# A change to a kernel

A Trainium2 kernel in raw Bass. Each change is traced through the code before it is run; then its result is given, and at the end why.

## The inputs

From the reference program:

~~~python
kernel_name = 'mk_seq_preln_d1_jaxref_r4_89ed1e'
_drawn_inputs = setup_inputs
def setup_inputs(seed: int=0):
    np.random.seed(seed)
    _w = jnp.asarray
    def _L0_attn_setup():
        import jax, jax.numpy as jnp
        import numpy as np
        ALPHA = 1.2
        A = 1.0
        BANDWIDTH = 1.0
        D_INTRINSIC = 2
        SPHERE_RADIUS = 1.0
        NUM_HEADS = 16
        HIDDEN = 256
        HEAD_DIM = HIDDEN // NUM_HEADS
        EPS = 1e-07
        def _l2norm(t):
            n = jnp.sqrt(jnp.sum(t * t, axis=-1, keepdims=True))
            return t / jnp.maximum(n, 1e-12)
        key = jax.random.key(seed)
        k1, k2, k3, k4, k5 = jax.random.split(key, 5)
        B, S = (2, 512)
        scale = 0.02
        return {'x': jax.random.normal(k1, (B, S, HIDDEN), dtype=jnp.float32), 'w_qkv': jax.random.normal(k2, (3 * HIDDEN, HIDDEN), dtype=jnp.float32) * scale, 'b_qkv': jnp.zeros((3 * HIDDEN,), dtype=jnp.float32), 'w_out': jax.random.normal(k3, (HIDDEN, HIDDEN), dtype=jnp.float32) * scale, 'b_out': jnp.zeros((HIDDEN,), dtype=jnp.float32)}
    _L0_attn_in = _L0_attn_setup()
    def _L0_ffn_setup():
        import jax, jax.numpy as jnp
        import numpy as np
        TOP_K = 2
        key = jax.random.key(seed)
        ks = jax.random.split(key, 8)
        B, S, D = (2, 512, 256)
        N_r, N_s = (16, 2)
        u = jax.random.normal(ks[0], (B, S, D), dtype=jnp.float32)
        centroids = jax.random.normal(ks[1], (N_r, D), dtype=jnp.float32)
        expert_biases = jnp.zeros((N_r,), dtype=jnp.float32)
        Wr = jax.random.normal(ks[2], (N_r, D, D), dtype=jnp.float32) * (1.0 / np.sqrt(D))
        br = jax.random.normal(ks[3], (N_r, D), dtype=jnp.float32) * 0.01
        Ws = jax.random.normal(ks[4], (N_s, D, D), dtype=jnp.float32) * (1.0 / np.sqrt(D))
        bs = jax.random.normal(ks[5], (N_s, D), dtype=jnp.float32) * 0.01
        return {'u': u, 'centroids': centroids, 'expert_biases': expert_biases, 'Wr': Wr, 'br': br, 'Ws': Ws, 'bs': bs}
    _L0_ffn_in = _L0_ffn_setup()
    _d = {'L0_attn_x': _L0_attn_in['x'], 'L0_attn_w_qkv': _L0_attn_in['w_qkv'], 'L0_attn_b_qkv': _L0_attn_in['b_qkv'], 'L0_attn_w_out': _L0_attn_in['w_out'], 'L0_attn_b_out': _L0_attn_in['b_out'], 'L0_ffn_centroids': _L0_ffn_in['centroids'], 'L0_ffn_expert_biases': _L0_ffn_in['expert_biases'], 'L0_ffn_Wr': _L0_ffn_in['Wr'], 'L0_ffn_br': _L0_ffn_in['br'], 'L0_ffn_Ws': _L0_ffn_in['Ws'], 'L0_ffn_bs': _L0_ffn_in['bs']}
    _x0 = _d['L0_attn_x']
    _d['L0_attn_x'] = jax.random.normal(jax.random.fold_in(jax.random.key(seed), 1), (2, 2048, 256), dtype=_x0.dtype)
    del _x0
    return _d
def setup_inputs(seed=0):
    import zlib
    import numpy as np
    out = dict(_drawn_inputs(seed))
    spreads = {'L0_attn_b_qkv': (0.0, 0.1),
     'L0_attn_b_out': (0.0, 0.1),
     'L0_ffn_expert_biases': (0.0, 0.8)}
    factors = {'L0_attn_w_qkv': 8.0, 'L0_ffn_br': 8.0, 'L0_ffn_bs': 8.0}
    for name, (base, spread) in spreads.items():
        noise = np.random.default_rng([zlib.crc32(name.encode()), seed]).standard_normal(out[name].shape)
        drawn = base * np.exp(spread * noise) if base else spread * noise
        out[name] = jnp.asarray(drawn.astype(out[name].dtype))
    for name, factor in factors.items():
        out[name] = (out[name] * factor).astype(out[name].dtype)
    return out
~~~

## The kernel

This version passes the check below. Parts that the changes do not touch are left out, as marked.

~~~python
import concourse.bass as bass
from concourse import mybir
from contextlib import ExitStack
def pre_ln_arccos_attention_moe_kernel(nc, x, w_qkv, b_qkv, w_out, b_out, centroids, expert_biases,
                                       Wr, br, Ws, bs, out):
    fp32 = mybir.dt.float32
    bf16 = mybir.dt.bfloat16
    i32 = mybir.dt.int32
    ALU = mybir.AluOpType
    ACT = mybir.ActivationFunctionType
    AX = mybir.AxisListType
    B, S, D = x.shape
    P = 128
    HD = 16
    H = D // HD
    NH = B * H
    KT = S // P
    BT = KT // 2
    NB = 2 * NH
    KC = D // P
    NR = Wr.shape[0]
    NS = Ws.shape[0]
    G = 4
    NG = B * S // (G * P)
    GPB = NG // B
# ... lines 26 to 33 left out
    qk_parts = nc.dram_tensor("qk_parts", (2, 3, NH, HD, S), bf16, kind="Internal").ap()
    head_out = nc.dram_tensor("head_out", (NH, 4, 32, 512), fp32, kind="Internal").ap()
    row_scale = nc.dram_tensor("row_scale", (NH, 4, 512), fp32, kind="Internal").ap()
    v_park = nc.dram_tensor("v_park", (KT, P, D), fp32, kind="Internal").ap()
    NE = NR + 1
    NC = (NE + 1) // 2
    NX = NR + NS
    expert_w = nc.dram_tensor("expert_w", (NC, P, KC, 2 * D), fp32, kind="Internal").ap()
    ctx = ExitStack()
    with ctx:
# ... lines 44 to 50 left out
        V = sb("V", [P, NH, KT, HD], fp32)
# ... lines 52 to 57 left out
        NBIAS = 4 * D + NR
        bias3 = sb("bias3", [3, NBIAS], bf16)
        ones3 = sb("ones3", [3, P], bf16)
# ... lines 61 to 68 left out
        identb = sb("identb", [P, P], bf16)
# ... lines 70 to 73 left out
        def carve(dims, dt=fp32, parts=P):
# ... lines 75 to 80 left out
            assert at[0] <= 2 * BT * S
# ... lines 82 to 88 left out
        psum = pb("psum", [P, 8, 512], fp32)
# ... lines 90 to 92 left out
        w_t = late[:, 0:KC * 3 * D].rearrange("p (k n) -> p k n", k=KC)
# ... lines 94 to 162 left out
        assert TURNS == 2
        def real(k, j):
            return not isinstance(k, int) or 0 <= 2 * G * k + j < NT
        def weight_piece(i):
            bank = banks[i % 2]
            if i < 6:
                return w_t[:, :, i * P:(i + 1) * P], bank[:, 0:KC * P].rearrange("p (k n) -> p k n", k=KC)
# ... lines 170 to 198 left out
        def store_parts(sp, k, m):
            hold(sp, pt0_ok, (2 * k + m) * G + G)
            hold(sp, pt1_ok, (2 * k + m) * G + G)
            for c in range(4):
                for p in range(3):
                    dst = qk_parts[c // 2, p, bass.ds((k // (GPB // 2)) * H + c % 2 * 8, 8), :,
                                   bass.ds((k % (GPB // 2)) * 2 * GT + m * GT, GT)]
                    sp.dma_start(dst, parts_t[m][:, p * 4 + c, :]).then_inc(parts_out[m], 16)
        with nc.Block() as block:
            @block.gpsimd
            def _(pool):
# ... lines 210 to 215 left out
                nc.gpsimd.memset(identb[:, :], 0.0).then_inc(made, 1)
                nc.gpsimd.memset(ones3[:, :], 1.0).then_inc(made, 1)
# ... lines 218 to 222 left out
                for m in (ident, identb):
# ... lines 224 to 257 left out
            def _(sp):
# ... lines 259 to 262 left out
                for a, b, src in ((0, 3 * D, b_qkv), (3 * D, 4 * D, b_out), (4 * D, NBIAS, expert_biases)):
                    sp.dma_start(bias_row[:, a:b], src.rearrange("(a n) -> a n", a=1)).then_inc(b_in, 16)
                for dst, src in ((wo_nat, w_out.rearrange("(c p) d -> p c d", p=P)), (cen_nat, centroids),
                                 (be_rows[0:NR, :], br), (be_rows[NR:NX, :], bs)):
                    sp.dma_start(dst, src).then_inc(e_in, 16)
                sp.wait_ge(bias_ok, 5)
                for i in range(3):
                    sp.dma_start(bias3[i:i + 1, :], bias_part[i]).then_inc(b3_in, 16)
# ... lines 271 to 273 left out
            def _(act):
                for i in range(0, 8, 2):
                    act.wait_ge(w_ps, i + 1)
                    dst, src = weight_piece(i)
                    nc.scalar.activation(dst, src, ACT.Copy).then_inc(w_sb[0], 1)
# ... lines 279 to 327 left out
            def _(dve):
# ... lines 329 to 395 left out
                for i in range(1, 8, 2):
                    dve.wait_ge(w_ps, i + 1)
                    dst, src = weight_piece(i)
                    nc.vector.tensor_copy(dst, src).then_inc(w_sb[1], 1)
# ... lines 400 to 405 left out
            def _(pe):
                pe.wait_ge(made, 11 + NR)
                pe.wait_ge(w_in, 16)
                for i in range(8):
# ... lines 410 to 413 left out
                    for kc in range(KC):
# ... lines 415 to 417 left out
                        elif i == 6:
# ... lines 419 to 436 left out
                def project(k, j):
# ... lines 438 to 443 left out
                    for dst, a, b, done in ((ps_qk[j % 2], 0, 2 * D, qk_ps), (ps_v[j % 2], 2 * D, 3 * D, v_ps)):
                        for c in range(KC):
                            mm = nc.tensor.matmul(dst, xn_t[j // G][:, c, q:q + P], w_t[:, c, a:b],
                                                  start=(c == 0), stop=(c == KC - 1))
                        mm.then_inc(done, 1)
                def parts_rows(k, j):
                    t = 2 * G * k + j
                    pe.wait_ge(low_ok, t + 1)
                    for half, (ok, ps) in enumerate(((pt0_ok, pt0_ps), (pt1_ok, pt1_ps))):
                        wait(pe, ok, t)
                        for b in range(8 * half, 8 + 4 * half):
                            mm = nc.tensor.transpose(ps_pt[half][:, (b - 8 * half) * P:(b - 8 * half + 1) * P],
                                                     parts[j % 4][:, b // 4, b % 4 * P:(b % 4 + 1) * P],
                                                     identb[:, :])
                        mm.then_inc(ps, 1)
# ... lines 459 to 464 left out
                slots(pe, slot)
                pe.wait_ge(b3_in, 48)
        nc.disable_value_cache = True
        ps_sum = banks[0]
        CW = 1024
        PER = S // CW
        ps_cos = [psum[:, 1 + 2 * b:3 + 2 * b, :].rearrange("p a b -> p (a b)") for b in range(2)]
        first = KC * 3 * D
        tk_x = late[:, first:first + D]
        tk_xt = late[:, first + D:first + 2 * D].rearrange("p (k n) -> p k n", k=KC)
        tk_qk = late[:, first + 2 * D:first + 4 * D]
        tk_rest = late[:, first + 4 * D:first + 6 * D]
        tk_parts = late[:, first + 6 * D:first + 9 * D].bitcast(bf16).rearrange("p (a n) -> p a n", a=3)
        tk_rows = late[:, first + 6 * D:first + 9 * D].bitcast(bf16).rearrange("p (a n) -> p a n", a=12)
        tk_v = late[:, first + 9 * D:first + 10 * D]
        assert first + 10 * D == NH // 2 * KT * HD
        late_v = late.rearrange("p (t h d) -> p t h d", t=KT, h=H)
        ps_tv = banks[5]
        ps_tqk = banks[6]
        tk_in = sem("tk_in")
        tk_xn = sem("tk_xn")
        tk_xt_ps = sem("tk_xt_ps")
        tk_xt_ok = sem("tk_xt_ok")
        tk_ps = sem("tk_ps")
        tk_raw = sem("tk_raw")
        tk_sq = sem("tk_sq")
        tk_qn = sem("tk_qn")
        tk_split = sem("tk_split")
        tk_low = sem("tk_low")
        tk_pt_ps = sem("tk_pt_ps")
        tk_pt_ok = sem("tk_pt_ok")
        tk_v_out = sem("tk_v_out")
        tk_out = sem("tk_out")
        tk_step = sem("tk_step")
        v_in = sem("v_in")
        TOKENS = KT
        cos_ps = sem("cos_ps")
        cos_ok = sem("cos_ok")
        square_ok = sem("square_ok")
        first_act = sem("first_act")
        first_pool = sem("first_pool")
        first_log = sem("first_log")
        log_ok = sem("log_ok")
        half_ok = sem("half_ok")
        sums_ok = sem("sums_ok")
        atan_ok = sem("atan_ok")
        log2_ok = sem("log2_ok")
        score_ok = sem("score_ok")
        nc_ok = sem("nc_ok")
        vp_ok = sem("vp_ok")
        sum_ps = sem("sum_ps")
        sum_ok = sem("sum_ok")
        head_stored = sem("head_stored")
# ... lines 518 to 524 stand in the diff
        assert at[0] <= BT * S
        w_ring = [room[:, i * 1024:(i + 1) * 1024].rearrange("p (k n) -> p k n", k=KC) for i in range(3)]
        side_den, side_nrow, side_scl = (room[0:4 * H, i * 512:(i + 1) * 512] for i in range(3))
        side_raw = room[:, 3072:3584].rearrange("p (c n) -> p c n", c=KC)
        side_scale = room[:, 3584:4096].rearrange("p (c n) -> p c n", c=KC)
        side_u = room[:, 3584:4096].rearrange("p (a d) -> p a d", a=2)
        ps_side = banks[5:7]
        ps_misc = banks[7]
        e_nat = rows2
        e_other = u2_t[:, :, :, :].rearrange("p h c n -> p (h c n)").rearrange("p (k n) -> p k n", k=KC)
        e_t = e_other
        cut = [0]
        def small(*dims):
            n = 2
            for d in dims:
                n *= d
            v = small2[:, cut[0]:cut[0] + n]
            cut[0] += n
            return v.rearrange("p (a d) -> p a d", a=2) if dims else v
        s_stat, s_mean = small(6), small(2)
        s_log, s_inv, s_tmp = small(), small(), small()
        s_top, s_sum, s_max = small(), small(), small()
        s_exp, s_eq, s_first, s_left = small(NR), small(NR), small(NR), small(NR)
        NQ = 2 * H + 1
        tk_stat, tk_mean = small2[:, 0:6], small2[:, 6:8]
        tk_sum, tk_inv, tk_tmp = (small2[:, 8 + i * NQ:8 + (i + 1) * NQ] for i in range(3))
        MAGIC = float(0x5f3759df)
        CHUNKS = {2: (0, 4), 3: (4, NC)}
        def halves(m):
            return [(c, h) for c in range(*CHUNKS.get(m, (0, 0))) for h in range(2)]
        en_in = sem("en_in")
        en_sum = sem("en_sum")
        et_ps = sem("et_ps")
        et_ok = sem("et_ok")
        et_out = sem("et_out")
        side_sums = sem("side_sums")
        side_scl_ok = sem("side_scl_ok")
        side_scl_out = sem("side_scl_out")
        side_in = sem("side_in")
        side_attn = sem("side_attn")
        side_y = sem("side_y")
        side_var = sem("side_var")
        side_inv = sem("side_inv")
        side_u_ok = sem("side_u_ok")
        side_u_ps = sem("side_u_ps")
        side_ut = sem("side_ut")
        side_l_ps = sem("side_l_ps")
        side_log = sem("side_log")
        side_l_ok = sem("side_l_ok")
        side_exp = sem("side_exp")
        side_gate = sem("side_gate")
        side_g_ps = sem("side_g_ps")
        side_gt = sem("side_gt")
# ... lines 578 to 588 left out
        def summed(m, beside, piece):
            return beside == "tail" and m in (0, 3) and piece == 1
# ... lines 591 to 599 left out
        assert at[0] <= BT * S
# ... lines 601 to 665 left out
        assert NS == 2 and NR % 4 == 0 and WEIGHTS < SIDE and NR == TOKENS
        def periods(engine, emit):
            for m in range(4):
                emit(0, m, "weights" if m == 3 else "")
            with engine.Fori(1, WEIGHTS - 1) as k:
                for m in range(4):
                    emit(k, m, "weights")
            for m in range(4):
                emit(WEIGHTS - 1, m, "weights")
            with engine.Fori(WEIGHTS, SIDE) as k:
                for m in range(4):
                    emit(k, m, "")
            for m in range(4):
                emit(SIDE, m, "tail")
            with engine.Fori(SIDE + 1, LAST) as k:
                for m in range(4):
                    emit(k, m, "tail")
            for m in range(4):
                emit(LAST, m, "tail")
        def expert(k, m):
            return 0 if isinstance(k, int) and k == 0 else 4 * (k - 1) + m + 1
        def has(k, m):
            return not (isinstance(k, int) and 4 * k + m >= NB)
        def new_token(k, m):
            return not (isinstance(k, int) and (expert(k, m) >= TOKENS or (k == 0 and m < 3)))
        def old_token(k, m):
            return not (isinstance(k, int) and k == 0)
        def starts(k, m):
            return isinstance(k, int) and k == SIDE and m == 0
        def ends(k, m):
            return isinstance(k, int) and 4 * k + m == NB - 1
        with nc.Block() as block:
            @block.sync
            def _(sp):
                def side_chunk(k, c):
                    if c >= 3 or not isinstance(k, int) or k > SIDE:
                        hold(sp, side_e_ok, (k - SIDE) * 2 * NE + (4 * (c - 2) if c >= 3 else (-6, -2, 0)[c]))
                    wide = D if c == NC - 1 else 2 * D
                    sp.dma_start(w_ring[c % 3][:, :, 0:wide], expert_w[c, :, :, 0:wide]).then_inc(side_w[c % 3], 16)
                def side_rows(k):
                    t2 = k - SIDE
                    if not isinstance(k, int) or k > SIDE:
# ... lines 708 to 718 left out
                def side_before(k, m):
                    if m == 0 and isinstance(k, int) and k == SIDE:
                        sp.wait_ge(head_stored, H * 16)
                        sp.wait_ge(et_out, NE * 16)
                        for dst, r in ((side_den, HD), (side_nrow, HD + 1)):
                            sp.dma_start(dst, head_out[0:H, :, r, :].rearrange("h j s -> (h j) s")
# ... lines 725 to 740 left out
                def side_store(k):
                    hold(sp, side_e_ok, (k - SIDE + 1) * 2 * NE)
                    sp.dma_start(out_rows[bass.ds((k - SIDE) * 2 * P, 2 * P), :].rearrange(
# ... lines 744 to 750 left out
                def load_token(t):
                    sp.dma_start(tk_x, x_rows[bass.ds((KT + t) * P, P), :]).then_inc(tk_in, 16)
                def token_after(k, m):
                    t = expert(k, m)
                    if old_token(k, m):
                        hold(sp, tk_pt_ok, t * 2)
                        for c in range(4):
                            for p in range(3):
                                sp.dma_start(qk_parts[c // 2, p, H + c % 2 * 8:H + c % 2 * 8 + 8, :, bass.ds((t - 1) * P, P)],
                                             tk_rows[:, p * 4 + c, :]).then_inc(tk_out, 16)
                    if new_token(k, m):
# ... lines 762 to 769 left out
                def emit(k, m, beside):
                    n = 4 * k + m
                    if beside == "tail":
                        side_before(k, m)
                    if beside == "weights":
                        if isinstance(k, int) and k == 0:
                            for e, dst in enumerate((e_nat[:, :, :], e_other)):
                                sp.dma_start(dst, Ws[e].rearrange("(c p) d -> p c d", p=P)).then_inc(en_in, 16)
# ... lines 778 to 780 left out
                    if beside == "weights" and not old_token(k, m) and new_token(k, m):
                        load_token(0)
                    if ends(k, m):
# ... lines 784 to 787 left out
                        for dst, row in sum_rows:
                            for own, q in sum_halves:
                                sp.dma_start(dst[own:own + 4 * (H - 1), :],
# ... lines 791 to 804 left out
                    else:
# ... lines 806 to 809 left out
                        if ends(k, m):
                            for dst, row in sum_rows:
                                for own, q in sum_halves:
                                    sp.dma_start(dst[own + 4 * (H - 1):own + 4 * H, :], evac[row:P:32, q]).then_inc(t_sums, 16)
                            sp.dma_start(raw[P - HD:P, KC - 1, :], evac[0:HD, :]).then_inc(raw_in, 16)
                    if beside == "weights":
                        hold(sp, et_ok, expert(k, m) + 1)
                        if isinstance(k, int) and k == 0:
                            dst = expert_w[NC - 1, :, :, 0:D]
                        else:
                            dst = expert_w[bass.ds(2 * (k - 1) + m // 2, 1), :, :, m % 2 * D:(m % 2 + 1) * D].rearrange(
                                "o p k n -> (o p) k n")
                        sp.dma_start(dst, e_t).then_inc(et_out, 16)
                    if beside == "weights":
                        token_after(k, m)
                    if beside == "tail" and not ends(k, m):
# ... lines 826 to 834 left out
            def _(pe):
                def cosines(dst, m, i, q0, n):
                    buf = m // 2 % 2
                    keys = (m % 2 * BT + i) * P
                    return nc.tensor.matmul(dst, stacks[:, 1, buf, keys:keys + P],
                                            stacks[:, 0, buf, q0:q0 + n], start=True, stop=True)
                def pieces(m, i, first):
                    for j in range(PER):
                        wait(pe, cos_ok, first + j - 1)
                        for q in range(0, CW, 512):
                            mm = cosines(ps_cos[j % 2][:, q:q + 512], m, i, j * CW + q, 512)
                        mm.then_inc(cos_ps, 1)
# ... lines 847 to 850 left out
                def add(k, m, i):
                    piece = [a <= i < b for a, b in (LAST_PIECES if ends(k, m) else EXP_PIECES)].index(True)
                    pe.wait_ge(vp_ok, (4 * k + m) * len(EXP_PIECES) + piece + 1)
                    if m % 2 == 0 and i == 0:
                        wait(pe, sum_ok, 2 * k + m // 2)
                    for j in range(4):
                        mm = nc.tensor.matmul(ps_sum[32 * j:32 * j + 32, :], vp[:, i, :],
                                              X[:, m % 2, i, j * 512:(j + 1) * 512],
                                              start=(m % 2 == 0 and i == 0), stop=(m % 2 == 1 and i == BT - 1),
                                              tile_position=(0, 32 * j))
                    mm.then_inc(sum_ps, 1)
                def side_chunk(k, c, h):
                    if h == 0:
                        pe.wait_ge(side_w[c % 3], ((k - SIDE) * 3 + c // 3 + 1) * 16)
                    wide = D if c == NC - 1 else 2 * D
                    wait(pe, side_e_ok, (k - SIDE) * 2 * NE + (4 * c + 2 * h - 2 if c else h - 1))
                    dst = ps_side[h][:, 0:wide]
                    for kc in range(KC):
                        mm = nc.tensor.matmul(dst, u2_t[:, h, kc, :], w_ring[c % 3][:, kc, 0:wide],
                                              start=(kc == 0), stop=(kc == KC - 1 and wide == 2 * D))
                    if wide == D:
                        mm = nc.tensor.matmul(dst, gate2_t[:, h, :], be_rows[:, :], start=False, stop=True)
                    mm.then_inc(side_e_ps, 1)
                def side_work(k, m):
                    t2 = k - SIDE
                    if m == 0:
                        pe.wait_ge(side_attn, t2 + 1)
                        for h in range(2):
                            dst = ps_misc[:, h * D:(h + 1) * D]
                            for c in range(KC):
                                nc.tensor.matmul(dst, side_raw[:, c, h * P:(h + 1) * P], wo_t[:, c, :],
                                                 start=(c == 0), stop=False)
                            mm = nc.tensor.matmul(dst, ones3[:, :], bias3[:, 3 * D:4 * D], start=False, stop=True)
                        mm.then_inc(side_y, 1)
                    if m == 1:
                        pe.wait_ge(side_u_ok, (t2 + 1) * 2)
                        for h in range(2):
                            for c in range(KC):
                                mm = nc.tensor.transpose(ps_misc[:, (h * KC + c) * P:(h * KC + c + 1) * P],
                                                         side_u[:, h, c * P:(c + 1) * P], ident[:, :])
                        mm.then_inc(side_u_ps, 1)
                        pe.wait_ge(side_ut, t2 + 1)
                        for h in range(2):
                            dst = ps_misc[:, h * NR:(h + 1) * NR]
                            for c in range(KC):
                                nc.tensor.matmul(dst, u2_t[:, h, c, :], cen_t[:, c, :], start=(c == 0), stop=False)
                            mm = nc.tensor.matmul(dst, ones3[:, :], bias3[:, 4 * D:NBIAS], start=False, stop=True)
                        mm.then_inc(side_l_ps, 1)
                    if m == 2:
                        pe.wait_ge(side_gate, t2 + 1)
                        for h in range(2):
                            mm = nc.tensor.transpose(ps_misc[0:NX, h * P:(h + 1) * P], gate2[:, h, :], ident[:, :])
# ... lines 903 to 934 stand in the diff
                    else:
                        pe.wait_ge(en_in, (expert(k, m) + 2) * 16)
                    for kc in range(KC):
                        for oc in range(KC):
                            mm = nc.tensor.transpose(ps_misc[:, (kc * KC + oc) * P:(kc * KC + oc + 1) * P],
                                                     e_nat[:, oc, kc * P:(kc + 1) * P], ident[:, :])
                    mm.then_inc(et_ps, 1)
                def emit(k, m, beside):
                    todo = halves(m) if beside == "tail" else []
                    if ends(k, m):
                        side_work(k, m)
                        for c, h in todo:
                            side_chunk(k, c, h)
                        todo = []
                    if m % 2 == 0 and has(k, m + 2):
                        pe.wait_ge(stack_in, (2 * k + m // 2 + 2) * LOADS)
                    if has(k, m + 1):
                        mult(k, m + 1, 0)
                    for i in range(BT):
                        add(k, m, i)
                    if has(k, m + 1):
                        for i in range(1, BT):
                            mult(k, m + 1, i)
                    if has(k, m + 2):
                        clip(k, m + 2, 0)
                    if beside == "tail" and not starts(k, m) and not ends(k, m):
                        side_work(k, m)
# ... lines 962 to 971 stand in the diff
                        side_chunk(k, c, h)
                    if beside == "weights":
                        weights(k, m)
                    if starts(k, m):
                        side_work(k, m)
                pe.wait_ge(stack_in, 2 * LOADS)
                for i in range(BT):
                    clip(0, 0, i)
                for i in range(EARLY):
                    clip(0, 1, i)
                for i in range(BT):
                    mult(0, 0, i)
                for i in range(EARLY, BT):
                    clip(0, 1, i)
                periods(pe, emit)
            @block.vector
            def _(dve):
                def clip(k, m, i):
                    n = 4 * k + m
                    first = clips(n, i) - PER
                    wait(dve, sum_ps, (n - 2) * BT + i + 1)
                    for j in range(PER):
                        dve.wait_ge(cos_ps, first + j + 1)
                        nc.vector.tensor_scalar(X[:, m % 2, i, j * CW:(j + 1) * CW], ps_cos[j % 2],
                                                -CLIP, CLIP, ALU.max, ALU.min).then_inc(cos_ok, 1)
                def mult(k, m, i):
                    n = 4 * k + m
                    first = mults(n, i) - PER
                    for piece, (a, b) in enumerate(HALF_PIECES):
                        if i == a:
                            dve.wait_ge(half_ok, n * len(HALF_PIECES) + piece + 1)
                    for j in range(PER):
                        dve.wait_ge(cos_ps, first + j + 1)
                        part = X[:, m % 2, i, j * CW:(j + 1) * CW]
                        nc.vector.tensor_tensor(part, ps_cos[j % 2], part, ALU.mult).then_inc(cos_ok, 1)
                def values(k, m, piece, beside):
                    n = 4 * k + m
                    a, b = (LAST_PIECES if ends(k, m) else EXP_PIECES)[piece]
                    dve.wait_ge(score_ok, n * len(EXP_PIECES) + piece + 1)
                    if not ends(k, m) and summed(m, beside, piece):
                        dve.sem_inc(sums_ok, 1)
                    elif not ends(k, m):
                        nc.vector.reduce_sum(ncol[:, a:b], X[:, m % 2, a:b, :], AX.X).then_inc(sums_ok, 1)
                        dve.wait_ge(sums_ok, n * len(EXP_PIECES) + piece + 1)
                    wait(dve, sum_ps, (n - 1) * BT + b)
                    nc.vector.reciprocal(vp[:, a:b, HD:HD + 1].rearrange("p t o -> p (t o)"), ncol[:, a:b]).then_inc(nc_ok, 1)
                    dve.wait_ge(nc_ok, n * len(EXP_PIECES) + piece + 1)
                    if beside == "tail":
                        dve.wait_ge(v_in, 16)
                        own_v = late_v[:, m % 2 * BT + a:m % 2 * BT + b, bass.ds(2 * (k - SIDE) + m // 2, 1), :].rearrange(
                            "p t o d -> p t (o d)")
                    else:
# ... lines 1024 to 1037 left out
                def side_residual(k):
                    t2 = k - SIDE
# ... lines 1040 to 1050 left out
                def side_normal(k):
                    t2 = k - SIDE
# ... lines 1053 to 1071 left out
                def side_choose(k):
                    t2 = k - SIDE
# ... lines 1074 to 1091 left out
                def side_gather(k, c, h):
                    t2 = k - SIDE
                    dve.wait_ge(side_e_ps, t2 * 2 * NC + 2 * c + h + 1)
                    if c == NC - 1:
                        nc.vector.tensor_tensor(rows2[:, h, :], ps_side[h][:, 0:D], rows2[:, h, :],
                                                ALU.add).then_inc(side_e_ok, 1)
                        return
                    for e in (2 * c, 2 * c + 1):
                        nc.vector.scalar_tensor_tensor(rows2[:, h, :], ps_side[h][:, e % 2 * D:(e % 2 + 1) * D],
                                                       gate2[:, h, e:e + 1], rows2[:, h, :],
                                                       ALU.mult, ALU.add).then_inc(side_e_ok, 1)
                        dve.wait_ge(side_e_ok, t2 * 2 * NE + 4 * c + 2 * h + e % 2 + 1)
                def side_work(k, m):
                    if m == 0:
                        side_residual(k)
                    if m == 1:
                        side_normal(k)
                    if m == 2:
                        side_choose(k)
                TOKEN_STEPS, FEWER = 19, 1
                taken = [0]
                def tie(ins, apart=False):
                    taken[0] = taken[0] + 1
                    ins.then_inc(tk_step, 1)
                    if apart:
                        hold(dve, tk_step, taken[0])
                    else:
                        dve.wait_ge(tk_step, taken[0])
                def token_norms(k, m):
                    t = expert(k, m)
                    before, now = old_token(k, m), new_token(k, m)
                    taken[0] = t * TOKEN_STEPS - FEWER if before else 0
                    if now:
                        dve.wait_ge(tk_in, (t + 1) * 16)
                        tie(nc.vector.bn_stats(tk_stat, tk_x), True)
                        tie(nc.vector.bn_aggr(tk_mean, tk_stat))
                        tie(nc.vector.tensor_scalar(tk_sum[:, 2 * H:NQ], tk_mean[:, 1:2], LN_EPS, None, ALU.add))
                    if before:
                        dve.wait_ge(tk_sq, t)
                        tie(nc.vector.reduce_sum(tk_sum[:, 0:2 * H], tk_rest.rearrange("p (h d) -> p h d", d=HD), AX.X))
                    a, b = 0 if before else 2 * H, NQ if now else 2 * H
                    own, inv, tmp = tk_sum[:, a:b], tk_inv[:, a:b], tk_tmp[:, a:b]
                    tie(nc.vector.tensor_scalar_max(own, own, TINY * TINY))
                    tie(nc.vector.tensor_single_scalar(tmp.bitcast(i32), own.bitcast(i32), 1, ALU.logical_shift_right))
                    tie(nc.vector.tensor_scalar(inv.bitcast(i32), tmp.bitcast(i32), -1.0, MAGIC, ALU.mult, ALU.add))
                    for _ in range(3):
                        tie(nc.vector.tensor_tensor(tmp, inv, inv, ALU.mult))
                        tie(nc.vector.tensor_tensor(tmp, tmp, own, ALU.mult))
                        tie(nc.vector.tensor_scalar(tmp, tmp, -0.5, 1.5, ALU.mult, ALU.add))
                        tie(nc.vector.tensor_tensor(inv, inv, tmp, ALU.mult))
                    if before:
                        nc.vector.tensor_tensor(tk_qk.rearrange("p (h d) -> p h d", d=HD),
                                                tk_qk.rearrange("p (h d) -> p h d", d=HD),
                                                tk_inv[:, 0:2 * H].unsqueeze(2).broadcast_to([P, 2 * H, HD]),
                                                ALU.mult).then_inc(tk_qn, 1)
# ... lines 1147 to 1163 stand in the diff
                        return
                    dve.wait_ge(tk_ps, t + 1)
                    wait(dve, tk_low, t)
                    nc.vector.tensor_copy(tk_qk, ps_tqk).then_inc(tk_raw, 1)
                    wait(dve, tk_v_out, t * 16)
                    nc.vector.tensor_copy(tk_v, ps_tv[:, D:2 * D]).then_inc(tk_raw, 1)
                def weights(k, m):
                    shared = isinstance(k, int) and k == 0
                    if shared:
                        dve.wait_ge(en_in, 32)
                        nc.vector.tensor_tensor(e_nat[:, :, :], e_nat[:, :, :], e_other, ALU.add).then_inc(en_sum, 1)
                    dve.wait_ge(et_ps, expert(k, m) + 1)
                    wait(dve, et_out, expert(k, m) * 16)
                    nc.vector.tensor_scalar(e_t, ps_misc.rearrange("p (k n) -> p k n", k=KC),
                                            1.0 / NS if shared else 1.0, None, ALU.mult).then_inc(et_ok, 1)
                def emit(k, m, beside):
                    todo = halves(m) if beside == "tail" else []
                    if ends(k, m):
                        for c, h in todo:
                            side_gather(k, c, h)
                        todo = []
                    for piece in range(len(LAST_PIECES if ends(k, m) else EXP_PIECES)):
                        values(k, m, piece, beside)
                    if has(k, m + 1):
                        for i in range(BT):
                            mult(k, m + 1, i)
                    if m % 2 == 1:
                        head = 2 * k + m // 2
                        dve.wait_ge(sum_ps, (head + 1) * KT)
                        wait(dve, head_stored, head * 16)
                        nc.vector.tensor_copy(evac[:, :], ps_sum).then_inc(sum_ok, 1)
                    if beside == "tail" and not starts(k, m):
                        if m == 0:
                            steps[0] = SCALE_STEPS + (k - SIDE) * PAIR_STEPS
                        side_work(k, m)
                    if starts(k, m):
                        side_scales()
                        assert steps[0] == SCALE_STEPS
                    if beside == "weights":
                        token_norms(k, m)
# ... lines 1204 to 1211 stand in the diff
                            side_gather(k, c, h)
                    for c, h in todo[BT:]:
                        side_gather(k, c, h)
                    if beside == "weights":
                        weights(k, m)
                    if starts(k, m):
                        side_work(k, m)
                    if beside == "tail" and m == 3 and isinstance(k, int) and k == SIDE:
                        assert steps[0] == SCALE_STEPS + PAIR_STEPS
                for i in range(BT):
                    clip(0, 0, i)
                for m in range(2):
                    dve.wait_ge(parts_out[m], TURNS * 192 + 1)
                for i in range(EARLY):
                    clip(0, 1, i)
                for i in range(BT):
                    mult(0, 0, i)
                for i in range(EARLY, BT):
                    clip(0, 1, i)
                periods(dve, emit)
            @block.gpsimd
            def _(pool):
                def square(k, m, i):
                    pool.wait_ge(cos_ok, clips(4 * k + m, i))
                    own = X[:, m % 2, i, :]
                    nc.gpsimd.tensor_tensor(own, own, own, ALU.mult).then_inc(square_ok, 1)
                def token_parts(t):
                    hold(pool, tk_qn, t)
                    hold(pool, tk_out, (t - 1) * 192 + 1)
                    nc.gpsimd.tensor_copy(tk_parts[:, 0, :], tk_qk).then_inc(tk_split, 1)
                    hold(pool, tk_split, 3 * t - 2)
                    nc.gpsimd.tensor_tensor(tk_rest, tk_qk, tk_parts[:, 0, :], ALU.subtract).then_inc(tk_split, 1)
                    hold(pool, tk_split, 3 * t - 1)
                    nc.gpsimd.tensor_copy(tk_parts[:, 1, :], tk_rest).then_inc(tk_split, 1)
                    hold(pool, tk_split, 3 * t)
                    nc.gpsimd.tensor_tensor(tk_parts[:, 2, :], tk_rest, tk_parts[:, 1, :], ALU.subtract).then_inc(tk_low, 1)
                def emit(k, m, beside):
                    if beside == "weights" and old_token(k, m):
                        token_parts(expert(k, m))
                    if has(k, m + 2):
                        for i in range(BT):
                            square(k, m + 2, i)
                    if beside == "weights" and new_token(k, m):
                        t = expert(k, m)
                        pool.wait_ge(tk_raw, t * 2 + 1)
                        nc.gpsimd.tensor_tensor(tk_rest, tk_qk, tk_qk, ALU.mult).then_inc(tk_sq, 1)
                for i in POOL_FIRST:
                    pool.wait_ge(cos_ok, clips(0, i))
                    own = X[:, 0, i, :]
                    nc.gpsimd.tensor_tensor(own, own, own, ALU.mult).then_inc(first_pool, 1)
                for i in range(BT):
                    square(0, 1, i)
                periods(pool, emit)
            @block.scalar
            def _(act):
# ... lines 1267 to 1289 left out
                def scores(k, m, beside):
# ... lines 1291 to 1304 left out
                    for piece, (a, b) in enumerate(EXP_PIECES):
                        if summed(m, beside, piece):
# ... lines 1307 to 1314 left out
                def emit(k, m, beside):
                    scores(k, m, beside)
                    if beside == "tail" and m == 1:
                        act.wait_ge(side_var, (k - SIDE + 1) * 2)
                        nc.scalar.activation(s_log, s_mean[:, :, 1], ACT.Ln, bias=eps_c).then_inc(side_log, 1)
                        act.wait_ge(side_log, k - SIDE + 1)
                        nc.scalar.activation(s_inv, s_log, ACT.Exp, scale=-0.5).then_inc(side_inv, 1)
                    if beside == "tail" and m == 2:
                        act.wait_ge(side_l_ok, k - SIDE + 1)
# ... lines 1324 to 1382 left out
        with nc.Block() as block:
# ... lines 1384 to 1415 left out
            def _(sp):
# ... lines 1417 to 1428 left out
                for i, part in enumerate((0, 1, 2, 0, 1, 0)):
# ... lines 1430 to 1436 left out
                sp.wait_ge(side_out, KT // 2 * 16)
# ... lines 1438 to 1454 left out
            def _(pe):
# ... lines 1456 to 1458 left out
                for c in range(KC):
                    for a in range(2):
                        mm = nc.tensor.matmul(ps_scale[c][:, a * 256:(a + 1) * 256], sel[:, 2 * c + a, :], scl,
                                              start=True, stop=True)
                    mm.then_inc(sb_ps, 1)
                pe.wait_ge(t_in, NC * 16)
                def y(k, j):
# ... lines 1466 to 1468 left out
                    for c in range(KC):
                        mm = nc.tensor.matmul(ps_y[:, 0:D], attn[:, c, j * P:(j + 1) * P], wo_t[:, c, :],
                                              start=(c == 0), stop=(c == KC - 1))
                    mm.then_inc(y_ps, 1)
                def u_rows(k, j):
# ... lines 1474 to 1476 left out
                    for c in range(KC):
                        mm = nc.tensor.transpose(ps_u[:, c * P:(c + 1) * P], u[:, c * P:(c + 1) * P], ident[:, :])
                    mm.then_inc(u_ps, 1)
                def logits(k, j):
# ... lines 1481 to 1485 left out
                    nc.tensor.matmul(ps_l, ones3[:, :], bias3[:, 4 * D:NBIAS], start=False, stop=True).then_inc(l_ps, 1)
                def gates(k, j):
# ... lines 1488 to 1490 left out
                    nc.tensor.transpose(ps_gt[0:6 * NX, 0:P], gate_p[j % 2].rearrange("p a e -> p (a e)"),
                                        identb[:, :]).then_inc(g_ps, 1)
                def experts(k, j, c):
                    wait(pe, e_ok, (k * G + j) * STEPS + (-4, -2, -1, 2, 4, 6, 8, 10, 12)[c])
                    wide = 2 * D if c < NR // 2 else D
                    dst = ps_e[c % 3][:, 0:wide]
                    for kc in range(KC):
                        mm = nc.tensor.matmul(dst, u_t[j % 2][:, kc, :], we_t[c][:, kc, :],
                                              start=(kc == 0), stop=(kc == KC - 1 and wide == 2 * D))
                    if wide == D:
                        pe.wait_ge(gt_ok, k * G + j + 1)
                        pe.wait_ge(be_in, 96)
                        mm = nc.tensor.matmul(dst, gate_t[j % 2], be_stack, start=False, stop=True)
                    mm.then_inc(e_ps, 1)
# ... lines 1505 to 1689 left out
def kernel(**inputs):
# ... lines 1691 to 1700 left out
    for i, (shape, dtype) in enumerate(_OUTS):
# ... lines 1702 to 1706 left out
~~~

## The check

Each version is built for the chip and then run in the instruction-level simulator with its race detector on. The run must end, and the outputs must be finite and agree with the reference within bounds. A version can fail by a data race, a semaphore race, a deadlock, NaN or inf, wrong values, a read of memory that it has not written, or a refusal by the build. The simulator fills memory that was never written with NaN and refuses most reads of bytes that still belong to an earlier tile.

## Change 1, to the kernel above

~~~diff
--- before.py
+++ after.py
@@ -518,7 +518,7 @@
         LOADS = 11 * 16
         LAST = NB // 4 - 1
         SIDE = (LAST + 1) // 2
-        assert B == 2 and LAST + 1 - SIDE == KT // 2
+        assert KC == 2 and B == 2 and LAST + 1 - SIDE == KT // 2
         room = V[:, 0:H, :, :].rearrange("p a b c -> p (a b c)")
         at[0] = 0
         we_t = [carve([KC, D if c == NC - 1 else 2 * D]) for c in range(NC)]
@@ -903,32 +903,39 @@
                         mm.then_inc(side_g_ps, 1)
                     if m == 3:
                         pe.wait_ge(side_gt, t2 + 1)
-                def token_rows(k, m):
+                def token_step(k, m, i):
                     t = expert(k, m)
-                    if old_token(k, m):
-                        pe.wait_ge(tk_low, t)
-                        for half, dst in enumerate((ps_tqk.bitcast(bf16), ps_tv[:, D:2 * D].bitcast(bf16))):
-                            for b in range(8 * half, 8 + 4 * half):
-                                mm = nc.tensor.transpose(dst[:, (b - 8 * half) * P:(b - 8 * half + 1) * P],
-                                                         tk_parts[:, b // 4, b % 4 * P:(b % 4 + 1) * P], identb[:, :])
-                            mm.then_inc(tk_pt_ps, 1)
-                    if new_token(k, m):
+                    before, now = old_token(k, m), new_token(k, m)
+                    if now and i == 2:
                         pe.wait_ge(tk_xn, t + 1)
                         for c in range(KC):
                             mm = nc.tensor.transpose(ps_tv[:, c * P:(c + 1) * P], tk_x[:, c * P:(c + 1) * P], ident[:, :])
                         mm.then_inc(tk_xt_ps, 1)
-                def token_project(k, m):
-                    t = expert(k, m)
-                    if not new_token(k, m):
-                        return
-                    pe.wait_ge(tk_xt_ok, t + 1)
-                    if old_token(k, m):
-                        pe.wait_ge(tk_pt_ok, t * 2)
-                    for dst, a, b in ((ps_tqk, 0, 2 * D), (ps_tv[:, D:2 * D], 2 * D, 3 * D)):
+                    if before and i in (3, 4):
+                        half = i - 3
+                        if half == 0:
+                            pe.wait_ge(tk_low, t)
+                        dst = (ps_tqk.bitcast(bf16), ps_tv[:, D:2 * D].bitcast(bf16))[half]
+                        for b in range(8 * half, 8 + 4 * half):
+                            mm = nc.tensor.transpose(dst[:, (b - 8 * half) * P:(b - 8 * half + 1) * P],
+                                                     tk_parts[:, b // 4, b % 4 * P:(b % 4 + 1) * P], identb[:, :])
+                        mm.then_inc(tk_pt_ps, 1)
+                    if now and i == 5:
+                        pe.wait_ge(tk_xt_ok, t + 1)
+                        if before:
+                            pe.wait_ge(tk_pt_ok, t * 2 - 1)
+                        nc.tensor.matmul(ps_tqk, tk_xt[:, 0, :], w_t[:, 0, 0:2 * D], start=True, stop=False)
+                    if now and i == 6:
+                        nc.tensor.matmul(ps_tqk, tk_xt[:, 1, :], w_t[:, 1, 0:2 * D], start=False, stop=False)
+                        nc.tensor.matmul(ps_tqk, ones3[:, :], bias3[:, 0:2 * D], start=False, stop=True)
+                    if now and i == 7:
+                        if before:
+                            pe.wait_ge(tk_pt_ok, t * 2)
+                        dst = ps_tv[:, D:2 * D]
                         for c in range(KC):
-                            nc.tensor.matmul(dst, tk_xt[:, c, :], w_t[:, c, a:b], start=(c == 0), stop=False)
-                        mm = nc.tensor.matmul(dst, ones3[:, :], bias3[:, a:b], start=False, stop=True)
-                    mm.then_inc(tk_ps, 1)
+                            nc.tensor.matmul(dst, tk_xt[:, c, :], w_t[:, c, 2 * D:3 * D], start=(c == 0), stop=False)
+                        mm = nc.tensor.matmul(dst, ones3[:, :], bias3[:, 2 * D:3 * D], start=False, stop=True)
+                        mm.then_inc(tk_ps, 1)
                 def weights(k, m):
                     if isinstance(k, int) and k == 0:
                         pe.wait_ge(en_sum, 1)
@@ -962,10 +969,8 @@
                     for i in range(BT):
                         if i and has(k, m + 2):
                             clip(k, m + 2, i)
-                        if beside == "weights" and i == 3:
-                            token_rows(k, m)
-                        if beside == "weights" and i == 6:
-                            token_project(k, m)
+                        if beside == "weights":
+                            token_step(k, m, i)
                         for c, h in todo[i:i + 1]:
                             side_chunk(k, c, h)
                     for c, h in todo[BT:]:
@@ -1147,17 +1152,19 @@
                     if now:
                         nc.vector.tensor_scalar(tk_x, tk_x, tk_mean[:, 0:1], tk_inv[:, 2 * H:NQ], ALU.subtract,
                                                 ALU.mult).then_inc(tk_xn, 1)
-                def token_rows(k, m):
+                def token_rows(k, m, i):
                     t = expert(k, m)
-                    if old_token(k, m):
-                        dve.wait_ge(tk_pt_ps, t * 2)
-                        for half, src in enumerate((ps_tqk.bitcast(bf16), ps_tv[:, D:2 * D].bitcast(bf16))):
-                            n = 8 - 4 * half
-                            nc.vector.tensor_copy(tk_rows[:, 8 * half:8 * half + n, :],
-                                                  src.rearrange("p (c n) -> p c n", c=n)).then_inc(tk_pt_ok, 1)
-                    if new_token(k, m):
+                    if i == 3 and new_token(k, m):
                         dve.wait_ge(tk_xt_ps, t + 1)
                         nc.vector.tensor_copy(tk_xt, ps_tv[:, 0:D].rearrange("p (k n) -> p k n", k=KC)).then_inc(tk_xt_ok, 1)
+                    if i in (4, 5) and old_token(k, m):
+                        half = i - 4
+                        if half == 0:
+                            dve.wait_ge(tk_pt_ps, t * 2)
+                        src = (ps_tqk.bitcast(bf16), ps_tv[:, D:2 * D].bitcast(bf16))[half]
+                        n = 8 - 4 * half
+                        nc.vector.tensor_copy(tk_rows[:, 8 * half:8 * half + n, :],
+                                              src.rearrange("p (c n) -> p c n", c=n)).then_inc(tk_pt_ok, 1)
                 def token_raw(k, m):
                     t = expert(k, m)
                     if not new_token(k, m):
@@ -1204,8 +1211,8 @@
                     for i in range(BT):
                         if has(k, m + 2):
                             clip(k, m + 2, i)
-                        if beside == "weights" and i == 4:
-                            token_rows(k, m)
+                        if beside == "weights":
+                            token_rows(k, m, i)
                         if beside == "weights" and i == 7:
                             token_raw(k, m)
                         for c, h in todo[i:i + 1]:
~~~

### Trace

1. The diff, hunk by hunk.
- Hunk 1: the assert gains `KC == 2`.
- Hunk 2 (PE): `token_rows` and `token_project` merge into `token_step(k, m, i)`. i=2: transposes of `tk_x` into `ps_tv[:, 0:D]` (bank 5). i=3: bf16 transposes into `ps_tqk` (bank 6). i=4: bf16 transposes into `ps_tv[:, D:2*D]` (bank 5). i=5,6: q/k matmuls into bank 6. i=7: v matmuls into bank 5. Semaphores `tk_xn`, `tk_xt_ps`, `tk_low`, `tk_pt_ps`, `tk_xt_ok`, `tk_pt_ok`, `tk_ps`.
- Hunk 3: the PE calls `token_step` for every i in 0..7.
- Hunk 4 (DVE): the `tk_xt` copy moves to i=3, and the `tk_rows` copies to i=4 and i=5.
- Hunk 5: the DVE calls `token_rows(k, m, i)` for every i.

2. Sizes. D=256, P=128, so KC=2 and the assert holds. S=2048 gives KT=16, BT=8, so i runs 0..7 and every step is reached. TOKENS=16. `expert(0,m)=0`; `expert(1,0)=1`; `expert(k,m)=4(k-1)+m+1`. Period (0,3) has t=0, now true, before false. Periods t=1..15 have both true. t=16 has before only.

3. Bank 5 in the old order. The PE issued, at i=3, the half-1 transposes into `ps_tv[:, D:2*D]`, then the x transposes into `ps_tv[:, 0:D]` with `then_inc(tk_xt_ps, 1)`. The DVE copy of `ps_tv[:, 0:D]` waited on `tk_xt_ps >= t+1`. Matmuls complete in program order on TensorE, so that wait also covered the half-1 writes. The next PE write to bank 5 followed `pe.wait_ge(tk_xt_ok, t + 1)`. PE and DVE accesses to bank 5 were separated on both sides.

4. Bank 5 in the new order, t=1 (period k=1, m=0).
- PE i=2: `wait_ge(tk_xn, 2)`, two transposes write bank 5 bytes 0..1023 per partition, `tk_xt_ps` becomes 2.
- DVE i=3: `wait_ge(tk_xt_ps, 2)`, then `tensor_copy(tk_xt, ps_tv[:, 0:D]...)` reads bytes 0..1023, `tk_xt_ok` becomes 2.
- PE i=3: `wait_ge(tk_low, 1)`, eight transposes into bank 6.
- PE i=4: half=1, no wait inside `token_step`; four transposes write bank 5 bytes 1024..2047, all 128 partitions.
Does anything order the PE write at i=4 against the DVE read at i=3? The wait on `tk_xt_ok` stands only under `i == 5`, after the i=4 write. The only other candidate is the `cos_ok` handshake of `clip`, which precedes `token_step` in the loop.

5. The `cos_ok` handshake. PER = 2048/1024 = 2. The printed `pieces` waits `wait(pe, cos_ok, first + j - 1)` before writing `ps_cos[j % 2]`. The PE `clip` wrapper and the definition of `first` are left out. What the wait must protect is fixed by the printed buffers: piece j of clip i reuses `ps_cos[j]`, last read by the DVE in piece j of clip i-1. With count c0 of pieces before clip 4, j=0 needs c0-1 and j=1 needs c0, which matches `first + j - 1` with first=c0. So the PE's clip(4) waits for the DVE's clip(3), both pieces.

6. DVE order in the loop: clip(3), then `token_rows(k,m,3)` with the `tk_xt` copy, then clip(4). The `cos_ok` increments the PE waited on come from clip(3), issued before the copy. They say nothing of the copy's completion. A wait on the DVE's clip(4) is impossible for the PE's clip(4), since the DVE's clip(4) waits on `cos_ps` from that same PE clip. So the PE reaches i=4 with at most "DVE clip(3) done" known.

7. The reverse order. The DVE copy waits on `tk_xt_ps` (PE i=2) and, through clip(3), on `cos_ps` of the PE's clip(3) and on `sum_ps` of the PE's adds of this period. All of these precede the PE's i=3 and i=4 transposes. No chain runs from the i=4 write to the copy either. On a real schedule the copy starts just as the DVE's clip(3) finishes, when the PE is released to issue clip(4) j=1 and then the four transposes, so the overlap is close in time. The Trainium skill, "PSUM — Partial Sum Buffer", states that two engines on one bank and quadrant collide even at disjoint columns, a TensorE write against a VectorE read included. The read of bytes 0..1023 and the write of bytes 1024..2047 share bank 5 on all four quadrants. This is an unordered bank conflict, in every period from t=1 to t=15; t=0 has no i=4 write and t=16 has no copy.

8. PE i=2 write to bank 5 against the previous period's `token_raw` read of `ps_tv[:, D:2*D]`. For t=1 it waits `tk_xn >= 2`, raised by the DVE in `token_norms` of this period, many tied instructions after that copy, and the PE's clips have waited on later `cos_ok` counts. The PE i=4 write of those same bytes comes later still. This one closes on `pe.wait_ge(tk_xn, t + 1)`.

9. Bank 6. PE i=3 writes after `tk_low >= t`; the pool's `tk_low` follows `tk_qn`, which follows `tk_sq` and `tk_raw >= 2(t-1)+1`, the earlier copy of `ps_tqk`. DVE i=4 reads after `tk_pt_ps >= 2t`. PE i=5 waits `tk_pt_ok >= 2t-1`: for t=1, value 1, the half-0 copy, the first of two in-order DVE increments. For t=15, 29. The overwrite is ordered.

10. DVE i=5 reads bank 5 bytes 1024..2047. The wait `tk_pt_ps >= 2t` stands at i=4 on the same queue and covers half 1. The next PE write to bank 5 is i=7, after `tk_pt_ok >= 2t`; `tk_xt_ok >= t+1` was waited at i=5. DVE half 0 overwrites `tk_rows`, aliasing `tk_parts`, only after both transpose halves finished. Ordered.

11. Accumulation. The q/k group opens at i=5 with `start=True` in bank 6 and closes at i=6. Between them clip(6) writes banks 1..4, and a `start=True` clears bits only in its own bank. The sum is two chunks plus bias, as before. The v group in bank 5 starts at i=7. `tk_ps` rises once per new token on the last matmul, covering bank 6 by program order.

12. Deadlock. PE i=5 needs DVE i=3 and i=4 copies; DVE i=4 needs PE clip(4) and PE i=4 transposes, both before PE i=5. PE clip(5) needs DVE clip(4) only. PE i=7 needs DVE i=5, which needs PE clip(5). No cycle. At t=16 the counts reach `tk_pt_ps`=32, `tk_pt_ok`=32 as before.

13. Weighing. Counts, values and progress hold. The one fault is step 7: the half-1 transposes into bank 5 at PE i=4 are unordered against the DVE copy of `ps_tv[:, 0:D]` at i=3, first at t=1. The lack of ordering holds on every schedule; the bytes are disjoint, so it is reported only as a bank conflict. The forecast is a data race of the PSUM bank kind.

Verdict before the run: it fails with a data race (chance of passing: 17 in 100).

### Result

The version failed with a data race.

~~~text
PsumBankConflict: PSUM bank conflict (core 0): PE WRITE(psum) and the earlier DVE READ(psum) both use PSUM bank 5, partitions 0-31, and nothing orders them: the earlier instruction is DVE instruction #446 and engine PE is only synchronized with DVE instructions through #445.
Prior Instruction I-14938 : DVE TensorCopy wait:S[tk_xt_ps]>=R[DVE_tmp_14935] out=[dt.float32@V_set+5888:[[8192, 128], [1, 256]]] in=[dt.float32@psum_set+2560:[[4096, 128], [1, 256]]]  update:S[tk_xt_ok]++1
Current Instruction I-4783 :  PE Matmult out=[dt.bfloat16@psum_set+5632:[[8192, 128], [1, 128]]] in=[dt.bfloat16@identb_set:[[128, 128], [1, 128]], dt.bfloat16@V_set+15360:[[16384, 128], [1, 128]]] start_tensor_calc=True stop_tensor_calc=True is_transpose=True tile_size=(128, 128) tile_position=(0, 0) 
~~~

## Trying a fix

Step 7 found it: DVE #446 is the `tk_xt` copy at i=3, the later PE transpose writes bank 5 at i=4, and PE knows DVE only through #445. The half-1 write needs `tk_xt_ok >= t + 1`, but only where `now` holds.

~~~diff
--- before.py
+++ after.py
@@ -916,4 +916,6 @@
                         if half == 0:
                             pe.wait_ge(tk_low, t)
+                        elif now:
+                            pe.wait_ge(tk_xt_ok, t + 1)
                         dst = (ps_tqk.bitcast(bf16), ps_tv[:, D:2 * D].bitcast(bf16))[half]
                         for b in range(8 * half, 8 + 4 * half):
~~~

The copy finishes before the half-1 transposes start. It needs only the PE transposes at i=2 and earlier clips, so the wait adds no cycle. At t=16 no copy raises `tk_xt_ok` to 17, and `elif now` omits the wait. The wait at i=5 stays for t=0. Other bank 5 and bank 6 handovers recount as ordered; a left-out wait on the sync queue is the remaining risk. Chance of passing: 90 in 100.

The patched version passed the check.

The run confirms that the wait clears the race report and brings no deadlock in the simulator; the patched version was not run on a chip. It cures the fault: the wait is on the copy's own increment. It gives up only the overlap of the half-1 transposes with the `tk_xt` copy. For t=1 to 15 the same wait at `i == 5` is now redundant; t=0 still needs it. The sync queue's left-out wait, named as a risk, brought no failure.

## Why change 1 failed

The rule, in the message and in the Trainium skill, "PSUM — Partial Sum Buffer", alike: two engines on one bank and quadrant need ordering even at disjoint columns. In the passing kernel the half-1 transposes came before the `tk_x` transposes that raise `tk_xt_ps`, so the copy's `dve.wait_ge(tk_xt_ps, t + 1)` covered them. On a chip, that page says an overlap raises the collision error and mostly gives the reader wrong data, here `tk_xt` (not run).

The trace in hindsight. Step 7 decided it, built on steps 4 and 6. Step 5 rested on left-out lines, the PE `clip` wrapper and its `first`, inferred from buffer reuse; the message bears that inference out, and shows that a conflict on disjoint bytes is reported. The patched version adds only the one wait and passes, so in the simulator the conclusions of steps 8 to 12 hold. Step 6 excludes, by the cycle it names, only a wait of the PE's clip(4) for the whole of the DVE's clip(4). What excludes a wait of piece j=1 for the DVE's piece j=0 is the count `first + j - 1`. The message does not give t; by the printed code t=1 is the first period that has both accesses. No second fault showed.

To carry over. When PE and DVE work on a PSUM tile is spread over different loop steps or reordered, list each bank's accesses in the new order. For every pair of a PE write and a DVE access in one bank and quadrant, disjoint columns included, find what orders the two. That can be a wait on the earlier access's own increment, a wait on the increment of a later compute instruction of the same engine, as in step 8, or a chain of such waits. A handshake met by an earlier DVE instruction does not cover a later one.
